# A change to a kernel

A Trainium2 kernel in Tile. Each change is traced through the code before it is run; then its result is given, and at the end why.

## The inputs

From the reference program:

~~~python
kernel_name = 'mk_gnn_resnorm_d1_gnn_r8_6c7342'
_drawn_inputs = setup_inputs
def setup_inputs(seed: int=0):
    np.random.seed(seed)
    _w = jnp.asarray
    def _rec_inputs():
        import jax
        import jax.numpy as jnp
        _gk = jax.random.key(seed)
        x = -0.0005121 + 1.001 * jax.random.normal(jax.random.fold_in(_gk, 1), (12500, 64), jnp.float32)
        _s = jax.random.randint(jax.random.fold_in(_gk, 2), (100000,), 0, 12500, jnp.int32)
        _d = jax.random.randint(jax.random.fold_in(_gk, 3), (100000,), 0, 12500, jnp.int32)
        _loop = jnp.arange(12500, dtype=jnp.int32)
        src = jnp.concatenate([_s, _d, _loop])
        dst = jnp.concatenate([_d, _s, _loop])
        _o = jnp.argsort(dst, stable=True)
        src = src[_o]
        dst = dst[_o]
        edge_attr_32 = 0.000216709 + 1.00012 * jax.random.normal(jax.random.fold_in(_gk, 12), (212500, 32), jnp.float32)
        return (x, src, dst, edge_attr_32)
    x, src, dst, edge_attr_32 = _rec_inputs()
    def _L0_gnn_setup():
        import jax, jax.numpy as jnp
        import numpy as np
        N_NODES = 6250
        N_EDGES = 100000
        D_NODE = 64
        D_EDGE = 32
        D_HID = 128
        def _mlp(x, W1, b1, W2, b2):
            return jax.nn.relu(x @ W1 + b1) @ W2 + b2
        key = jax.random.key(seed)
        ks = jax.random.split(key, 12)
        inp = {'nodes': jax.random.normal(ks[0], (N_NODES, D_NODE), dtype=jnp.float32), 'row': jax.random.randint(ks[1], (N_EDGES,), 0, N_NODES, dtype=jnp.int32), 'col': jax.random.randint(ks[2], (N_EDGES,), 0, N_NODES, dtype=jnp.int32), 'edge_features': jax.random.normal(ks[3], (N_EDGES, D_EDGE), dtype=jnp.float32)}
        d_in_msg = 2 * D_NODE + D_EDGE
        inp['mW1'] = jax.random.normal(ks[4], (d_in_msg, D_HID), dtype=jnp.float32) / np.sqrt(d_in_msg)
        inp['mb1'] = jnp.zeros((D_HID,), dtype=jnp.float32)
        inp['mW2'] = jax.random.normal(ks[5], (D_HID, D_NODE), dtype=jnp.float32) / np.sqrt(D_HID)
        inp['mb2'] = jnp.zeros((D_NODE,), dtype=jnp.float32)
        d_in_upd = 2 * D_NODE
        inp['uW1'] = jax.random.normal(ks[6], (d_in_upd, D_HID), dtype=jnp.float32) / np.sqrt(d_in_upd)
        inp['ub1'] = jnp.zeros((D_HID,), dtype=jnp.float32)
        inp['uW2'] = jax.random.normal(ks[7], (D_HID, D_NODE), dtype=jnp.float32) / np.sqrt(D_HID)
        inp['ub2'] = jnp.zeros((D_NODE,), dtype=jnp.float32)
        return inp
    _L0_gnn_all = _L0_gnn_setup()
    _L0_gnn_in = {k: v for k, v in _L0_gnn_all.items() if k in ('mW1', 'mb1', 'mW2', 'mb2', 'uW1', 'ub1', 'uW2', 'ub2')}
    del _L0_gnn_all
    return {'x': x, 'src': src, 'dst': dst, 'edge_attr_32': edge_attr_32, 'L0_gnn_mW1': _L0_gnn_in['mW1'], 'L0_gnn_mb1': _L0_gnn_in['mb1'], 'L0_gnn_mW2': _L0_gnn_in['mW2'], 'L0_gnn_mb2': _L0_gnn_in['mb2'], 'L0_gnn_uW1': _L0_gnn_in['uW1'], 'L0_gnn_ub1': _L0_gnn_in['ub1'], 'L0_gnn_uW2': _L0_gnn_in['uW2'], 'L0_gnn_ub2': _L0_gnn_in['ub2']}
def setup_inputs(seed=0):
    import zlib
    import numpy as np
    out = dict(_drawn_inputs(seed))
    spreads = {'L0_gnn_mb1': (0.0, 0.1),
     'L0_gnn_mb2': (0.0, 0.1),
     'L0_gnn_ub1': (0.0, 0.437),
     'L0_gnn_ub2': (0.0, 0.358)}
    factors = {}
    for name, (base, spread) in spreads.items():
        noise = np.random.default_rng([zlib.crc32(name.encode()), seed]).standard_normal(out[name].shape)
        drawn = base * np.exp(spread * noise) if base else spread * noise
        out[name] = jnp.asarray(drawn.astype(out[name].dtype))
    for name, factor in factors.items():
        out[name] = (out[name] * factor).astype(out[name].dtype)
    return out
~~~

## The kernel

This version passes the check below.

~~~python
from contextlib import ExitStack
import numpy as np
import concourse.bass as bass
import concourse.tile as tile
from concourse import mybir
from concourse.masks import make_identity
from concourse._compat import with_exitstack
F32 = mybir.dt.float32
BF16 = mybir.dt.bfloat16
I32 = mybir.dt.int32
U8 = mybir.dt.uint8
AF = mybir.ActivationFunctionType
ALU = mybir.AluOpType
ET = mybir.EngineType
PSUM = bass.MemoryType.PSUM
DRAM = bass.MemoryType.DRAM
P = 128
N = 12500
E = 212500
D = 64
DE = 32
H = 128
EPS = 1e-5
W = 32
TG = 3
GE = TG * P
G = (E + GE - 1) // GE
SB = 4
AHEAD = 16
RING = AHEAD + 4
BLOCKS = 3
NW = 2 * SB
NH = 3
NT = (E + P - 1) // P
NP = N + 44
CH = 512
NEAR_NODES = 1024
BITS = 16
NEAR_GROUPS = 24
SHORT = 10
TIMES = 4
EVERY = 4
BEGIN = 18
VCOLS = 64
def tiles_of(g):
    n = min(GE, E - g * GE)
    return [min(P, n - j * P) for j in range((n + P - 1) // P)]
def plan():
    import math
    def least(g):
        q = min(1.0, g * GE / E)
        return g * GE * N / E - 6.0 * math.sqrt((E - N) * q * (1 - q)) * N / E - 6
    chunks, b = [], 0
    for e in [c * CH for c in range(1, N // CH + 1)] + [N]:
        n = e - b
        chunks.append((b, *((P, n // P) if n % P == 0 else (n // 2, 2)),
                       next((g for g in range(G) if least(g) >= e), G)))
        b = e
    return chunks
PLAN = plan()
class Own:
    def __init__(self, nc, ctx):
        def on(name, *shape, of=nc.sbuf_tensor):
            return ctx.enter_context(of(name, list(shape), F32)).ap()
        self.s = [on(f"own_s{i}", P, TG, D + W) for i in range(RING)]
        self.st = [on(f"own_st{i}", P, SB * GE) for i in range(BLOCKS)]
        self.wm = [on(f"own_wm{i}", P, H) for i in range(NW)]
        self.h = [on(f"own_h{i}", P, TG, H) for i in range(NH)]
        self.ident = on("own_ident", P, P)
        self.one = on("own_one", P, 1)
        self.at = (nc.sbuf_base + 31) // 32 * 32
        self.xc = on("own_xc", P, NP)
        self.ps = [[on(f"own_ps{i}{k}", P, 512, of=nc.psum_tensor) for k in range(3)]
                   for i in range(2)]
@with_exitstack
def ordered(ctx: ExitStack, tc: tile.TileContext, a, own, ok):
    nc = tc.nc
    x, out = a["x"], a["out"]
    const = ctx.enter_context(tc.tile_pool(name="const", bufs=1))
    xwp = ctx.enter_context(tc.tile_pool(name="xw", bufs=2))
    iop = ctx.enter_context(tc.tile_pool(name="iota_ps", bufs=1, space=PSUM))
    ups = ctx.enter_context(tc.tile_pool(name="upd_ps", bufs=1, space=PSUM))
    early = ctx.enter_context(ExitStack())
    temp = early.enter_context(tc.tile_pool(name="temp", bufs=1))
    ident, wm = own.ident, own.wm
    xc = own.xc[: D + 2]
    xc_bytes = own.xc.bitcast(U8)
    src_sb = const.tile([P, NT], I32, name="src_sb")
    first = AHEAD * TG
    nc.sync.dma_start(src_sb[:, :first], a["src"][:, :first])
    loads, places_by, copy_by, relu_by, sums_by, wm_by, turn_by = ({} for _ in range(7))
    efs_by, hidden_by = {}, {}
    columned = {g: i for i, g in enumerate(range(BEGIN + EVERY, G - SHORT, EVERY))}
    def after(first, *others):
        tc.declare_no_dep(first.ins, group="quiet", reason="waits for the last of a step")
        for i in others:
            tc.add_manual_dep(
                first.ins, i.ins.name,
                mybir.DependencyInfo(mybir.DependencyClass.Sync, mybir.DependencyReason.DATA),
                reason="the kernel's own rings",
            )
        return first
    def gather(g):
        s = own.s[g % RING]
        loads[g] = [
            nc.gpsimd.indirect_dma_start(
                out=s[:p, j, :D], out_offset=None, in_=x[:, :],
                in_offset=bass.IndirectOffsetOnAxis(
                    ap=src_sb[:p, g * TG + j : g * TG + j + 1], axis=0),
            )
            for j, p in enumerate(tiles_of(g)) if j or g not in columned
        ]
        for i in loads[g]:
            after(i, *([turn_by[g - RING]] if g >= RING else []))
    iota_i = const.tile([P, W], F32, name="iota_i")
    nc.gpsimd.iota(iota_i, pattern=[[1, W]], base=0, channel_multiplier=0,
                   allow_small_or_imprecise_dtypes=True)
    ident_t = const.tile([P, P], F32, name="ident_t")
    make_identity(nc, ident_t)
    for g in range(AHEAD):
        gather(g)
    ones = const.tile([P, P], F32, name="ones")
    nc.vector.memset(ones, 1.0)
    eps = const.tile([P, 1], F32, name="eps")
    nc.vector.memset(eps, EPS)
    zero = const.tile([P, NP // P], F32, name="zero")
    nc.vector.memset(zero, 0.0)
    nc.vector.tensor_copy(ident, ident_t)
    nc.vector.memset(own.one, 1.0)
    iota = iop.tile([P, W], F32, name="iota")
    nc.vector.tensor_copy(iota, iota_i)
    nc.vector.memset(xc[:, N:], 0.0)
    first_i = temp.tile([P, G], I32, name="first_i")
    nc.sync.dma_start(first_i, a["firsts"].to_broadcast([P, G]))
    dlc_i = temp.tile([P, G * TG], I32, name="dlc_i")
    nc.sync.dma_start(dlc_i, a["dst_cols"])
    nc.sync.dma_start(xc[D : D + 1, :].rearrange("o (p n) -> o p n", p=P), zero)
    nc.sync.dma_start(xc[D + 1 :, :].rearrange("o (p n) -> o p n", p=P), ones[:, : NP // P])
    w1b = const.tile([D + 2, H], F32, name="w1b")
    nc.vector.memset(w1b[D : D + 1, :], 0.0)
    nc.scalar.dma_start(w1b[:D, :], a["mW1"][D : 2 * D, :])
    nc.scalar.dma_start(w1b[D + 1 :, :], a["mb1"][None, :])
    nc.scalar.dma_start(xc[:D, :NEAR_NODES], a["xT"][:, :NEAR_NODES])
    wm_loads = [
        [nc.sync.dma_start(t[:D, :], a["mW1"][:D, :]),
         nc.sync.dma_start(t[D + W :, :], a["mW1"][2 * D :, :])] for t in wm
    ]
    def bit(k):
        nodes = [NEAR_NODES + (N - NEAR_NODES) * i // BITS for i in (k, k + 1)]
        tiles = [first + (NT - first) * i // BITS for i in (k, k + 1)]
        nc.sync.dma_start(src_sb[:, slice(*tiles)], a["src"][:, slice(*tiles)])
        nc.sync.dma_start(xc[:D, slice(*nodes)], a["xT"][:, slice(*nodes)])
    halves = [(0, G // 2), (G // 2, G)]
    firsts_f = [own.ps[0][k][:, : g1 - g0] for k, (g0, g1) in enumerate(halves)]
    for f, (g0, g1) in zip(firsts_f, halves):
        nc.vector.tensor_copy(f, first_i[:, g0:g1])
    high = temp.tile([1, G], F32, name="high")
    nc.vector.memset(high, float(N - 1))
    nc.vector.memset(high[:, :NEAR_GROUPS], float(NEAR_NODES - W))
    start_f = temp.tile([1, G], F32, name="start_f")
    for f, (g0, g1) in zip(firsts_f, halves):
        nc.vector.tensor_scalar(start_f[:, g0:g1], f[0:1, :], 0.0, None, ALU.max)
    nc.vector.tensor_tensor(start_f, start_f, high, ALU.min)
    start_i = const.tile([1, G], I32, name="start_i")
    nc.vector.tensor_copy(start_i, start_f)
    dlc = const.tile([P, G * TG], F32, name="dlc")
    nc.vector.tensor_copy(dlc, dlc_i)
    for f, (g0, g1) in zip(firsts_f, halves):
        part = dlc[:, g0 * TG : g1 * TG].rearrange("p (g j) -> p g j", j=TG)
        nc.vector.tensor_tensor(
            part, part, f.unsqueeze(2).to_broadcast([P, g1 - g0, TG]), ALU.subtract)
    w2t = const.tile([D, H], F32, name="w2t")
    nc.scalar.dma_start(w2t, a["mW2T"])
    b2 = const.tile([D, 1], F32, name="b2")
    nc.scalar.dma_start(b2, a["mb2"][:, None])
    u1s = const.tile([D, H], F32, name="u1s")
    nc.scalar.dma_start(u1s, a["uW1"][D:, :])
    ux = const.tile([D + 1, H], F32, name="ux")
    nc.scalar.dma_start(ux[:D, :], a["uW1"][:D, :])
    ub1 = const.tile([H, 1], F32, name="ub1")
    nc.scalar.dma_start(ub1, a["ub1"][:, None])
    u2 = const.tile([H, D], F32, name="u2")
    nc.scalar.dma_start(u2, a["uW2"])
    u2b = const.tile([P, D], F32, name="u2b")
    nc.scalar.dma_start(u2b, a["ub2"][None, :].to_broadcast([P, D]))
    wps = ups.tile([H, CH], F32, name="u_ps").rearrange("p (n h) -> p n h", n=4)
    nc.tensor.matmul(wps[:, 0], w2t, u1s, start=True, stop=True)
    nc.tensor.matmul(wps[0:1, 1], b2, u1s, start=True, stop=True)
    wc = const.tile([H, H], F32, name="wc")
    nc.vector.tensor_copy(wc, wps[:, 0])
    nc.vector.tensor_copy(ux[D : D + 1, :], wps[0:1, 1])
    off = temp.tile([P, G * TG], F32, name="off")
    valid = temp.tile([P, 2], F32, name="valid")
    nc.vector.tensor_scalar(off, dlc, 0.0, 0.0, ALU.is_ge, ALU.add, accum_out=valid[:, 0:1])
    nc.vector.tensor_scalar(off, dlc, W - 1.0, 0.0, ALU.is_le, ALU.add, accum_out=valid[:, 1:2])
    low = temp.tile([1, G], F32, name="low")
    opens = [0, *(closes for *_, closes in PLAN)]
    for (base, *_), g0, g1 in zip([*PLAN, (N,)], opens, [*opens[1:], G]):
        if g0 < g1:
            nc.vector.memset(low[:, g0:g1], float(base))
    wrong = temp.tile([1, 2, G], F32, name="wrong")
    nwrong = temp.tile([1, 1], F32, name="nwrong")
    for f, (g0, g1) in zip(firsts_f, halves):
        nc.vector.tensor_tensor(wrong[:, 0, g0:g1], f[0:1, :], low[:, g0:g1], ALU.is_lt)
        nc.vector.tensor_tensor(wrong[:, 1, g0:g1], f[0:1, :], high[:, g0:g1], ALU.is_gt)
    nc.vector.tensor_reduce(nwrong, wrong, mybir.AxisListType.XY, ALU.add)
    vps = ups.tile([H, CH], F32, name="u_ps")
    for i in range(2):
        nc.tensor.matmul(vps[0:1, 0:1], ones[:, 0:1], valid[:, i : i + 1], start=i == 0,
                         stop=i == 1)
    nv = temp.tile([1, 1], F32, name="nv")
    nc.vector.tensor_tensor(nv, vps[0:1, 0:1], nwrong, ALU.subtract)
    nc.vector.tensor_scalar(ok, nv, float(E + P * G * TG), None, ALU.is_equal)
    agg = const.tile([P, NP], F32, name="agg")
    nc.vector.memset(agg, 0.0)
    early.close()
    up = ctx.enter_context(tc.tile_pool(name="upd", bufs=2))
    ixp = ctx.enter_context(tc.tile_pool(name="index", bufs=3))
    starts, xws, indices, columns_by = {}, {}, {}, {}
    def inputs(b):
        if b * SB >= G:
            return
        c0, c1 = b * SB * GE, min(E, (b + 1) * SB * GE)
        efs_by[b] = nc.sync.dma_start(own.st[b % BLOCKS][D + W :, : c1 - c0], a["efT"][:, c0:c1])
        after(efs_by[b], *([hidden_by[(b - BLOCKS + 1) * SB - 1]] if b >= BLOCKS else []))
    def columns(g):
        t, c = own.st[g // SB % BLOCKS], (g % SB) * GE
        return t, c, sum(tiles_of(g))
    def places(b):
        g, n = b * SB, min(SB, G - b * SB)
        if n <= 0:
            return
        _, v = nc.values_load_multi_w_load_instructions(
            start_i[0:1, g : g + n], engines=[ET.DVE], min_val=0, max_val=N - 1,
            skip_runtime_bounds_check_because="they were clamped to the nodes on the chip",
        )
        xw = xwp.tile([D + 2, SB, W], F32, name="xw")
        for i in range(n):
            starts[g + i] = v[i]
            nc.vector.tensor_copy(xw[:, i, :], xc[:, bass.ds(v[i], W)])
        xws[b] = xw, n
    def windows(b, wp, own_bank=True):
        xw, n = xws.pop(b)
        did = nc.tensor.matmul(wp[: n * W, :], xw[:, :n, :], w1b, start=True, stop=True)
        def copies():
            for i in range(n):
                g = b * SB + i
                c = nc.vector.tensor_copy(wm[g % NW][D : D + W, :], wp[i * W : (i + 1) * W, :])
                after(c, *([did] if own_bank else []), *([hidden_by[g - NW]] if g >= NW else []))
                wm_by[g] = c
        return did, copies
    def onehot(g):
        if g >= G:
            return
        places_by[g] = nc.vector.tensor_tensor(
            own.s[g % RING][:, :, D:], iota.unsqueeze(1).to_broadcast([P, TG, W]),
            dlc[:, g * TG : (g + 1) * TG].unsqueeze(2).to_broadcast([P, TG, W]), ALU.is_equal,
        )
        after(places_by[g], *([sums_by[g - RING]] if g >= RING else []))
    def turn(g, ps):
        s = own.s[g % RING]
        xt = ps[0][: D + W, :GE]
        did = [
            nc.tensor.transpose(xt[:, j * P : j * P + p], s[:p, j, :], ident[:p, :p])
            for j, p in enumerate(tiles_of(g))
        ]
        def copy(step):
            t, c, n = columns(g)
            turn_by[g] = step
            whole = [(slice(D + W), slice(n))]
            apart = [(slice(D, D + W), slice(P)), (slice(D + W), slice(P, n))]
            copies = [
                after(nc.scalar.activation(t[r, c : c + n][:, m], xt[r, m], AF.Copy), step)
                for r, m in (apart if g in columned else whole)
            ]
            if g >= BLOCKS * SB:
                after(copies[0], hidden_by[g - BLOCKS * SB])
            copy_by[g] = copies
            return copies
        return did, [*loads.pop(g), places_by[g]], copy
    def hidden(g, ps):
        t, c, n = columns(g)
        sizes = tiles_of(g)
        pre = ps[1][:, : TG * H].rearrange("p (j h) -> p j h", h=H)
        did = [
            nc.tensor.matmul(pre[:p, j, :], t[:, c + j * P : c + j * P + p], wm[g % NW],
                             start=True, stop=True)
            for j, p in enumerate(sizes)
        ]
        needs = [*copy_by[g], *columns_by.get(g, {}).values(), wm_by[g], efs_by[g // SB],
                 *(wm_loads[g] if g < NW else ())]
        def relu(step):
            hidden_by[g] = step
            h = own.h[g % NH]
            if len(set(sizes)) == 1:
                relu_by[g] = [nc.scalar.activation(h, pre, AF.Relu)]
            else:
                relu_by[g] = [nc.scalar.activation(h[:p, j, :], pre[:p, j, :], AF.Relu)
                              for j, p in enumerate(sizes)]
            for i in relu_by[g]:
                after(i, step, *([sums_by[g - NH]] if g >= NH else []))
            return relu_by[g]
        return did, needs, relu
    def sums(g, ps):
        h, s = own.h[g % NH], own.s[g % RING]
        sizes = tiles_of(g)
        sg = ps[2][:, : TIMES * W].rearrange("p (t w) -> p t w", w=W)
        counted = ps[2][0:1, TIMES * W :][:, :W]
        did = []
        for j, p in enumerate(sizes):
            did.append(nc.tensor.matmul(
                sg, h[:p, j, :],
                s[:p, j, D:].unsqueeze(1).to_broadcast([p, TIMES, W]),
                start=j == 0, stop=j == len(sizes) - 1))
        for j, p in enumerate(sizes):
            did.append(nc.tensor.matmul(counted, own.one[:p], s[:p, j, D:],
                                        start=j == 0, stop=j == len(sizes) - 1))
        def add(step):
            sums_by[g] = step
            at = bass.ds(starts.pop(g), W)
            return [
                after(nc.vector.tensor_tensor(agg[:, at], sg[:, 0, :], agg[:, at], ALU.add), step),
                after(nc.vector.tensor_tensor(xc[D : D + 1, at], counted,
                                              xc[D : D + 1, at], ALU.add), step),
            ]
        return did, [*relu_by[g], *copy_by[g]], add
    def update(base, p, n):
        rows, q = slice(base, base + p * n), p * n
        def load():
            xin = up.tile([P, 4, D], F32, name="xin")
            nc.sync.dma_start(xin[:p, :n], x[rows, :].rearrange("(p n) d -> p n d", p=p))
            return xin
        def first(xin):
            u_ps = ups.tile([H, CH], F32, name="u_ps")
            nc.tensor.matmul(u_ps[:, :q], wc, agg[:, rows], start=True, stop=False)
            nc.tensor.matmul(u_ps[:, :q], ux, xc[: D + 1, rows], start=False, stop=True)
            u = up.tile([H, CH], F32, name="u")
            nc.scalar.activation(u[:, :q], u_ps[:, :q], AF.Relu, bias=ub1)
            nc.vector.tensor_tensor(xin[:p, :n], xin[:p, :n],
                                    u2b[:p].unsqueeze(1).to_broadcast([p, n, D]), ALU.add)
            return xin, u
        def second(xu):
            xin, u = xu
            o_ps = ups.tile([H, CH], F32, name="u_ps")[:, : 4 * D].rearrange(
                "p (n d) -> p n d", n=4)
            for k in range(n):
                nc.tensor.matmul(o_ps[:p, k], u[:, k:q:n], u2, start=True, stop=True)
            y = up.tile([P, 4, D], F32, name="y")
            nc.vector.tensor_tensor(y[:p, :n], o_ps[:p, :n], xin[:p, :n], ALU.add)
            stats = up.tile([P, 4, nc.vector.BN_STATS_DIM], F32, name="stats")
            mv = up.tile([P, 4, nc.vector.BN_AGGR_DIM], F32, name="mv")
            for k in range(n):
                nc.vector.bn_stats(stats[:p, k], y[:p, k])
                nc.vector.bn_aggr(mv[:p, k], stats[:p, k])
            rstd = up.tile([P, 4], F32, name="rstd")
            nc.scalar.activation(rstd[:p, :n], mv[:p, :n, 1], AF.Sqrt, bias=eps[:p])
            return y, mv, rstd
        def third(ymr):
            y, mv, rstd = ymr
            nc.vector.reciprocal(rstd[:p, :n], rstd[:p, :n])
            o = up.tile([P, 4, D], F32, name="o")
            for k in range(n):
                nc.vector.tensor_scalar(
                    o[:p, k], y[:p, k], mv[:p, k, 0:1], rstd[:p, k : k + 1],
                    ALU.subtract, ALU.mult,
                )
            nc.sync.dma_start(out[rows, :].rearrange("(p n) d -> p n d", p=p), o[:p, :n])
        return [load, first, second, third]
    def indexes(i):
        if i < len(columned):
            t = (BEGIN + (i + 1) * EVERY) * TG
            raw = ixp.tile([1, P], I32, name="raw")
            nc.sync.dma_start(raw, a["src_rows"][t : t + 1, :])
            indices[i] = raw, ixp.tile([1, P], I32, name="index")
    def addresses(i):
        if i < len(columned):
            raw, index = indices[i]
            nc.vector.tensor_scalar(index, raw, 4.0, float(own.at), ALU.mult, ALU.add)
    def fetch(k):
        i, n = divmod(k - BEGIN, EVERY)
        if not 0 <= i < len(columned):
            return
        if n == 0:
            indexes(i + 1)
        if n == EVERY - 1:
            addresses(i + 1)
        g = BEGIN + (i + 1) * EVERY
        t, first_c, _ = columns(g)
        to, by = t.bitcast(U8), columns_by.setdefault(g, {})
        for engine, b, e in ((ET.DVE, 0, VCOLS), (ET.Activation, VCOLS, P)):
            c0, c1 = (b + (e - b) // EVERY * m for m in (n, n + 1))
            _, v = nc.values_load_multi_w_load_instructions(
                indices[i][1][0:1, c0:c1], engines=[engine],
                min_val=own.at, max_val=own.at + 4 * (N - 1),
                skip_runtime_bounds_check_because="a source is one of the nodes",
            )
            for c, at in zip(range(c0, c1), v):
                o = to[:D, 4 * (first_c + c) : 4 * (first_c + c + 1)]
                x_at = xc_bytes[:D, bass.ds(at - own.at, 4)]
                if engine == ET.DVE:
                    by[engine] = nc.vector.tensor_copy(o, x_at)
                else:
                    by[engine] = nc.scalar.activation(o, x_at, AF.Copy)
                after(by[engine], *([hidden_by[g - BLOCKS * SB]] if n == 0 and c == b else []))
    waiting = [(closes, update(base, p, n)) for base, p, n, closes in PLAN]
    now = []
    def step_update(g):
        nonlocal now
        if not now and waiting and waiting[0][0] <= g:
            steps = waiting.pop(0)[1]
            now = [steps[0](), *steps[1:]]
        elif now:
            got = now[1](now[0])
            now = [got, *now[2:]] if len(now) > 2 else []
    users = {part: [[], []] for part in (turn, hidden, sums)}
    def step(*work):
        parts, used = [], []
        for part, g in work:
            ps, old = own.ps[g % 2], users[part][g % 2]
            parts.append((part, g, *part(g, ps)))
            used += old
        did = [i for p in parts for i in p[2]]
        after(did[0], *used, *(i for p in parts for i in p[3]))
        copies = None
        for part, g, *_ in parts:
            if part is sums:
                for b in [b for b in xws if (b - 1) * SB <= g][:1]:
                    last, copies = windows(b, own.ps[g % 2][2][:, (TIMES + 1) * W :][:, :H])
                    did.append(last)
        for i in did[:-1]:
            tc.no_tile_sem_insts.add(i.ins.name)
            tc.add_to_no_dep_group("quiet", i.ins)
        for part, g, _, _, follow in parts:
            if part is sums:
                step_update(g)
            users[part][g % 2] = follow(did[-1])
            if part is sums and copies:
                copies()
                users[part][g % 2] += [wm_by[b * SB + i] for i in range(min(SB, G - b * SB))]
    inputs(0)
    inputs(1)
    places(0)
    windows(0, ups.tile([H, CH], F32, name="u_ps")[:, :H], False)[1]()
    onehot(0)
    onehot(1)
    indexes(0)
    addresses(0)
    made = summed = 0
    for k in range(G):
        if k < BITS:
            bit(k)
        if k % SB == 2:
            inputs(k // SB + 2)
        if k % SB == 1:
            places(k // SB + 1)
        if k < G - SHORT:
            step((turn, k), *([(hidden, k - 2)] if k > 1 else []),
                 *([(sums, k - 4)] if k > 3 else []))
            made, summed = max(0, k - 1), max(0, k - 3)
        else:
            step((turn, k))
            for _ in range(2):
                if summed < made:
                    step((sums, summed))
                    summed += 1
            for _ in range(2):
                if made <= k:
                    step((hidden, made))
                    made += 1
        onehot(k + 2)
        fetch(k)
        if k + AHEAD < G:
            gather(k + AHEAD)
    while summed < G:
        step((sums, summed))
        summed += 1
    while now or waiting:
        step_update(G)
R = 4
FULL = E // (P * R)
TAIL = E - FULL * R * P
LOAD = 4
NEAR = 3
ROWS = (N + P + P - 1) // P * P
SUMS = H + 1
CHUNKS = [(c * P * R, P, R) for c in range(N // (P * R))]
REST = N - len(CHUNKS) * P * R
CHUNKS.append((N - REST, REST // 2, 2))
assert REST % 2 == 0 and REST // 2 <= P and 0 < TAIL < P
@with_exitstack
def unordered(ctx: ExitStack, tc: tile.TileContext, a, own):
    nc = tc.nc
    x, out, src, dst = a["x"], a["out"], a["src"], a["dst_cols"]
    mW1, mb1, uW1 = a["mW1"], a["mb1"], a["uW1"]
    const = ctx.enter_context(tc.tile_pool(name="zconst", bufs=1))
    dram = ctx.enter_context(tc.tile_pool(name="zdram", bufs=1, space=DRAM))
    NF = FULL * R
    src_sb = const.tile([P, NF + 1], I32, name="zsrc_sb")
    nc.sync.dma_start(src_sb, src)
    dst_sb = const.tile([P, NF + 1], I32, name="zdst_sb")
    nc.scalar.dma_start(dst_sb, dst[:, : NF + 1])
    w1ab = const.tile([D + 1, 2, H], F32, name="w1ab")
    nc.sync.dma_start(w1ab[:D], mW1[0 : 2 * D, :].rearrange("(s k) h -> k s h", s=2))
    nc.vector.memset(w1ab[D : D + 1, 0, :], 0.0)
    nc.sync.dma_start(w1ab[D : D + 1, 1, :], mb1[None, :])
    w1c = const.tile([DE, H], F32, name="w1c")
    nc.sync.dma_start(w1c, mW1[2 * D :, :])
    w2 = const.tile([H, D], F32, name="w2")
    nc.sync.dma_start(w2, a["mW2"])
    b2 = const.tile([1, D], F32, name="zb2")
    nc.sync.dma_start(b2, a["mb2"][None, :])
    u1 = const.tile([D, 2, H], F32, name="u1")
    nc.sync.dma_start(u1, uW1.rearrange("(s k) h -> k s h", s=2))
    u1b = const.tile([H, 1], F32, name="u1b")
    nc.sync.dma_start(u1b, a["ub1"][:, None])
    u2 = const.tile([H, D], F32, name="zu2")
    nc.sync.dma_start(u2, a["uW2"])
    u2b = const.tile([1, D], F32, name="zu2b")
    nc.sync.dma_start(u2b, a["ub2"][None, :])
    xT_sb = own.xc[: D + 1, :N]
    nc.vector.memset(xT_sb[D : D + 1, :], 1.0)
    nc.scalar.dma_start(xT_sb[:D, :], a["xT"])
    ident = const.tile([P, P], F32, name="zident")
    make_identity(nc, ident)
    ones = const.tile([P, P], F32, name="zones")
    nc.vector.memset(ones, 1.0)
    eps = const.tile([P, 1], F32, name="zeps")
    nc.vector.memset(eps, EPS)
    before = const.tile([P, P], F32, name="before")
    nc.gpsimd.affine_select(
        before, ones, pattern=[[-1, P]], base=0, channel_multiplier=1,
        compare_op=ALU.is_gt, fill=0.0,
    )
    spare = const.tile([P, 1], F32, name="spare")
    nc.gpsimd.iota(spare, pattern=[[0, 1]], base=N, channel_multiplier=1,
                   allow_small_or_imprecise_dtypes=True)
    dst_f = const.tile([P, NF + 1], F32, name="zdst_f")
    away = const.tile([P, NF + 1], F32, name="away")
    nc.vector.tensor_copy(dst_f, dst_sb)
    nc.vector.tensor_scalar(away, dst_f, -1.0, spare, ALU.mult, ALU.add)
    tables = [dram.tile([ROWS, SUMS], F32, name=f"sums{r}") for r in range(R)]
    per = ROWS // P
    part = per // 3
    assert part * 3 == per
    with tc.tile_pool(name="zero", bufs=1) as zp:
        zero = zp.tile([P, part * SUMS], F32, name="zzero")
        nc.vector.memset(zero, 0.0)
        for t in tables:
            flat = t.rearrange("(p a) w -> p (a w)", p=P)
            for k in range(3):
                nc.sync.dma_start(flat[:, k * part * SUMS : (k + 1) * part * SUMS], zero)
    by_src = dram.tile([N, H], F32, name="by_src")
    by_dst = dram.tile([N, H], F32, name="zby_dst")
    with tc.tile_pool(name="nodes", bufs=3) as np_, tc.tile_pool(
        name="znodes_ps", bufs=1, space=PSUM
    ) as nps:
        for base, p, n in CHUNKS:
            s = np_.tile([P, R, H], F32, name="za")
            d = np_.tile([P, R, H], F32, name="zb")
            ps = nps.tile([P, R, 2, H], F32, name="zps")
            for k in range(n):
                nc.tensor.matmul(
                    ps[:p, k].rearrange("p s h -> p (s h)"), xT_sb[:, base + k : base + p * n : n],
                    w1ab.rearrange("k s h -> k (s h)"), start=True, stop=True,
                )
            nc.vector.tensor_copy(s[:p, :n], ps[:p, :n, 0, :])
            nc.scalar.activation(d[:p, :n], ps[:p, :n, 1, :], AF.Copy)
            rows = slice(base, base + p * n)
            nc.sync.dma_start(by_src[rows, :].rearrange("(p n) h -> p n h", p=p), s[:p, :n])
            nc.scalar.dma_start(by_dst[rows, :].rearrange("(p n) h -> p n h", p=p), d[:p, :n])
    with tc.tile_pool(name="zef", bufs=3) as efp, tc.tile_pool(
        name="zgather", bufs=NEAR + 2
    ) as gp, tc.tile_pool(name="zedge", bufs=3) as ep, tc.tile_pool(
        name="zedge_ps", bufs=2, space=PSUM
    ) as eps_:
        ef_tiles = {}
        gathered = {}
        span = LOAD * R * P
        def load(b):
            c0, c1 = b * span, min(E, (b + 1) * span)
            if c0 < c1:
                t = efp.tile([DE, span], F32, name="ef_t")
                nc.sync.dma_start(t[:, : c1 - c0], a["efT"][:, c0:c1])
                ef_tiles[b] = t
        def tiles(g):
            return (R, P) if g < FULL else (1, TAIL)
        def gather(g):
            m, p = tiles(g)
            s = gp.tile([P, R, H], F32, name="zs")
            d = gp.tile([P, R, H], F32, name="zd")
            for j in range(m):
                t = g * R + j
                for o, table, idx in ((s, by_src, src_sb), (d, by_dst, dst_sb)):
                    nc.gpsimd.indirect_dma_start(
                        out=o[:p, j, :], out_offset=None, in_=table[:, :],
                        in_offset=bass.IndirectOffsetOnAxis(ap=idx[:p, t : t + 1], axis=0),
                    )
            gathered[g] = s, d
        def edges(g):
            m, p = tiles(g)
            t0 = g * R
            row = eps_.tile([P, R, P], F32, name="row", tag="zps")
            same = ep.tile([P, R, P], F32, name="same")
            sums = ep.tile([P, R, SUMS], F32, name="sums")
            earlier = ep.tile([P, R], F32, name="earlier")
            unused = ep.tile([P, P], F32, name="unused")
            rows_to = ep.tile([P, R], I32, name="rows_to")
            go = ep.tile([P, R], F32, name="go")
            for j in range(m):
                nc.tensor.transpose(
                    row[:p, j, :p], dst_f[:p, t0 + j : t0 + j + 1].to_broadcast([p, p]),
                    ident[:p, :p],
                )
            for j in range(m):
                col = dst_f[:p, t0 + j : t0 + j + 1]
                nc.vector.scalar_tensor_tensor(
                    same[:p, j, :p], row[:p, j, :p], col, ones[:p, :p],
                    op0=ALU.is_equal, op1=ALU.mult, accum_out=sums[:p, j, H:SUMS],
                )
                nc.vector.scalar_tensor_tensor(
                    unused[:p, :p], row[:p, j, :p], col, before[:p, :p],
                    op0=ALU.is_equal, op1=ALU.mult, accum_out=earlier[:p, j : j + 1],
                )
            nc.vector.scalar_tensor_tensor(
                go[:p, :m], earlier[:p, :m], 0.0, away[:p, t0 : t0 + m],
                op0=ALU.is_gt, op1=ALU.mult,
            )
            nc.vector.tensor_tensor(rows_to[:p, :m], go[:p, :m], dst_f[:p, t0 : t0 + m], ALU.add)
            hp = eps_.tile([P, R, H], F32, name="hp", tag="zps")
            t = ef_tiles[g // LOAD]
            for j in range(m):
                c = (g % LOAD) * R * P + j * P
                nc.tensor.matmul(hp[:p, j, :], t[:, c : c + p], w1c, start=True, stop=True)
            s, d = gathered.pop(g)
            pre = ep.tile([P, R, H], F32, name="zpre")
            nc.vector.tensor_tensor(pre[:p, :m], hp[:p, :m], s[:p, :m], ALU.add)
            nc.vector.tensor_tensor(pre[:p, :m], pre[:p, :m], d[:p, :m], ALU.add)
            h = ep.tile([P, R, H], F32, name="zh")
            nc.scalar.activation(h[:p, :m], pre[:p, :m], AF.Relu)
            sp = eps_.tile([P, R, H], F32, name="sp", tag="zps")
            for j in range(m):
                nc.tensor.matmul(sp[:p, j, :], same[:p, j, :p], h[:p, j, :], start=True, stop=True)
            nc.scalar.activation(sums[:p, :m, :H], sp[:p, :m], AF.Copy)
            for j in range(m):
                nc.gpsimd.indirect_dma_start(
                    out=tables[j][:, :],
                    out_offset=bass.IndirectOffsetOnAxis(ap=rows_to[:p, j : j + 1], axis=0),
                    in_=sums[:p, j, :], in_offset=None, compute_op=ALU.add,
                )
        load(0)
        load(1)
        for g in range(NEAR):
            gather(g)
        for g in range(FULL + 1):
            if g % LOAD == 0:
                load(g // LOAD + 2)
            if g + NEAR <= FULL:
                gather(g + NEAR)
            edges(g)
    with tc.tile_pool(name="zupd", bufs=2) as up, tc.tile_pool(
        name="zupd_in", bufs=2
    ) as ip, tc.tile_pool(name="zupd_ps", bufs=2, space=PSUM) as ups:
        for base, p, n in CHUNKS:
            rows = slice(base, base + p * n)
            q = p * n
            tab = ip.tile([P, R, R, SUMS], F32, name="tab")
            for r in range(R):
                eng = nc.sync if r % 2 else nc.scalar
                eng.dma_start(
                    tab[:p, r, :n], tables[r][rows, :].rearrange("(p n) w -> p n w", p=p)
                )
            xin = ip.tile([P, R, D], F32, name="zxin")
            nc.sync.dma_start(xin[:p, :n], x[rows, :].rearrange("(p n) d -> p n d", p=p))
            nc.vector.tensor_tensor(tab[:p, 0, :n], tab[:p, 0, :n], tab[:p, 1, :n], ALU.add)
            nc.vector.tensor_tensor(tab[:p, 2, :n], tab[:p, 2, :n], tab[:p, 3, :n], ALU.add)
            nc.vector.tensor_tensor(tab[:p, 0, :n], tab[:p, 0, :n], tab[:p, 2, :n], ALU.add)
            hT_ps = ups.tile([H, P * R], F32, name="hT_ps", tag="zps")
            cT_ps = ups.tile([1, P * R], F32, name="cT_ps", tag="zps")
            for k in range(n):
                nc.tensor.transpose(hT_ps[:, k * p : (k + 1) * p], tab[:p, 0, k, :H], ident[:p, :p])
                nc.tensor.transpose(cT_ps[:, k * p : (k + 1) * p], tab[:p, 0, k, H:SUMS],
                                    ident[:p, :p])
            hT = up.tile([H, P * R], F32, name="hT")
            nc.scalar.activation(hT[:, :q], hT_ps[:, :q], AF.Copy)
            cT = up.tile([1, P * R], F32, name="cT")
            nc.vector.tensor_copy(cT[:, :q], cT_ps[:, :q])
            ag_ps = ups.tile([D, P * R], F32, name="ag_ps", tag="zps")
            nc.tensor.matmul(ag_ps[:, :q], w2, hT[:, :q], start=True, stop=False)
            nc.tensor.matmul(ag_ps[:, :q], b2, cT[:, :q], start=False, stop=True)
            ag = up.tile([D, P * R], F32, name="ag")
            nc.vector.tensor_copy(ag[:, :q], ag_ps[:, :q])
            xk = up.tile([D, P * R], F32, name="xk")
            for k in range(n):
                nc.vector.tensor_copy(xk[:, k * p : (k + 1) * p],
                                      xT_sb[:D, base + k : base + q : n])
            u_ps = ups.tile([H, P * R], F32, name="zu_ps", tag="zps")
            nc.tensor.matmul(u_ps[:, :q], u1[:, 0, :], xk[:, :q], start=True, stop=False)
            nc.tensor.matmul(u_ps[:, :q], u1[:, 1, :], ag[:, :q], start=False, stop=True)
            u = up.tile([H, P * R], F32, name="zu")
            nc.scalar.activation(u[:, :q], u_ps[:, :q], AF.Relu, bias=u1b)
            o_ps = ups.tile([P, R, D], F32, name="o_ps", tag="zps")
            for k in range(n):
                nc.tensor.matmul(o_ps[:p, k], u[:, k * p : (k + 1) * p], u2,
                                 start=True, stop=False)
                nc.tensor.matmul(o_ps[:p, k], ones[:1, :p], u2b, start=False, stop=True)
            y = up.tile([P, R, D], F32, name="zy")
            nc.vector.tensor_tensor(y[:p, :n], o_ps[:p, :n], xin[:p, :n], ALU.add)
            stats = up.tile([P, R, nc.vector.BN_STATS_DIM], F32, name="zstats")
            mv = up.tile([P, R, nc.vector.BN_AGGR_DIM], F32, name="zmv")
            for k in range(n):
                nc.vector.bn_stats(stats[:p, k], y[:p, k])
                nc.vector.bn_aggr(mv[:p, k], stats[:p, k])
            rstd = up.tile([P, R], F32, name="zrstd")
            nc.scalar.activation(rstd[:p, :n], mv[:p, :n, 1], AF.Sqrt, bias=eps[:p])
            nc.vector.reciprocal(rstd[:p, :n], rstd[:p, :n])
            o = up.tile([P, R, D], F32, name="zo")
            for k in range(n):
                nc.vector.tensor_scalar(
                    o[:p, k], y[:p, k], mv[:p, k, 0:1], rstd[:p, k : k + 1],
                    ALU.subtract, ALU.mult,
                )
            nc.sync.dma_start(out[rows, :].rearrange("(p n) d -> p n d", p=p), o[:p, :n])
@with_exitstack
def gnn_layer(ctx: ExitStack, nc, a):
    own = Own(nc, ctx)
    tc = ctx.enter_context(tile.TileContext(nc))
    flag = ctx.enter_context(tc.tile_pool(name="flag", bufs=1))
    ok = flag.tile([1, 1], I32, name="ok")
    with tc.manual_schedule():
        ordered(tc, a, own, ok)
    good = nc.values_load(ok[0:1, 0:1], min_val=0, max_val=1,
                          skip_runtime_bounds_check_because="a comparison's result")
    with tc.If(good == 0):
        with tc.manual_schedule():
            unordered(tc, a, own)
def kernel(**inputs):
    import concourse.bacc as bacc
    from concourse.bass_utils import run_bass_kernel_spmd
    v = {k.removeprefix("L0_gnn_"): np.asarray(a) for k, a in inputs.items()}
    x, ef = v["x"], v["edge_attr_32"]
    def padded(d, n, fill):
        return np.concatenate([d, np.full(n - len(d), fill, d.dtype)])
    arrays = {
        "x": x,
        "xT": x.T,
        "src": padded(v["src"], NT * P, 0).reshape(NT, P).T,
        "src_rows": padded(v["src"], NT * P, 0).reshape(NT, P),
        "dst_cols": padded(v["dst"], G * TG * P, -1).reshape(G * TG, P).T,
        "firsts": v["dst"][::GE].reshape(1, G),
        "efT": ef.T,
        "mW2T": v["mW2"].T,
    }
    for k in ("mW1", "mb1", "mW2", "mb2", "uW1", "ub1", "uW2", "ub2"):
        arrays[k] = v[k]
    nc = bacc.Bacc("TRN2", target_bir_lowering=False, num_devices=1)
    given, args = {}, {}
    for k, a in arrays.items():
        given[f"in_{k}"] = a = np.ascontiguousarray(a)
        args[k] = nc.dram_tensor(f"in_{k}", a.shape, mybir.dt.from_np(a.dtype),
                                 kind="ExternalInput").ap()
    args["out"] = nc.dram_tensor("out", (N, D), F32, kind="ExternalOutput").ap()
    gnn_layer(nc, args)
    r = run_bass_kernel_spmd(nc, [given], core_ids=[0])
    return r.results[0]["out"]
~~~

## The check

Each version is built for the chip and then run in the instruction-level simulator with its race detector on. The run must end, and the outputs must be finite and agree with the reference within bounds. A version can fail by a data race, a semaphore race, a deadlock, NaN or inf, wrong values, a read of memory that it has not written, or a refusal by the build. The simulator fills memory that was never written with NaN and refuses most reads of bytes that still belong to an earlier tile. Tile gives a tile its slot at its first write; tiles of one tag take their slots in the order in which the code first writes them, while other ready work may be reordered; a deadlock over slots is found when the kernel is built. The race detector takes semaphore waits and drains, with what follows from them, as order. Queue order serves between TensorE's matmuls and transposes, except in the row-tile case below; on another engine it does not order a compute instruction's write after an earlier compute instruction's read, whatever the distance. It also counts as data races, when nothing orders them, two engines on one PSUM bank and 32-partition quadrant, reads included; two matmuls from different row tiles of one tiling mode into one bank and quadrant; and two Pool instructions in which different Q7 cores both read or both write the same 16 partitions, the cores being counted from each operand's start partition. A wait on an engine's compute instruction covers its earlier compute instructions. Most reads of SBUF or PSUM bytes last written under another tensor's name are refused, padding included.

## Change 1, to the kernel above

~~~diff
--- before.py
+++ after.py
@@ -39,9 +39,11 @@
 NEAR_GROUPS = 24
 SHORT = 10
 TIMES = 4
-EVERY = 4
 BEGIN = 18
-VCOLS = 64
+VCOLS = (8, 12)
+ACOLS = (12, 8)
+COLS = sum(VCOLS + ACOLS)
+SPAN = 8
 def tiles_of(g):
     n = min(GE, E - g * GE)
     return [min(P, n - j * P) for j in range((n + P - 1) // P)]
@@ -58,6 +60,9 @@
         b = e
     return chunks
 PLAN = plan()
+COPIED = []
+while BEGIN - (-P * (len(COPIED) + 1) // COLS) < G - SHORT:
+    COPIED.append(BEGIN - (-P * (len(COPIED) + 1) // COLS))
 class Own:
     def __init__(self, nc, ctx):
         def on(name, *shape, of=nc.sbuf_tensor):
@@ -90,7 +95,7 @@
     nc.sync.dma_start(src_sb[:, :first], a["src"][:, :first])
     loads, places_by, copy_by, relu_by, sums_by, wm_by, turn_by = ({} for _ in range(7))
     efs_by, hidden_by = {}, {}
-    columned = {g: i for i, g in enumerate(range(BEGIN + EVERY, G - SHORT, EVERY))}
+    columned = set(COPIED)
     def after(first, *others):
         tc.declare_no_dep(first.ins, group="quiet", reason="waits for the last of a step")
         for i in others:
@@ -215,7 +220,7 @@
     nc.vector.memset(agg, 0.0)
     early.close()
     up = ctx.enter_context(tc.tile_pool(name="upd", bufs=2))
-    ixp = ctx.enter_context(tc.tile_pool(name="index", bufs=3))
+    ixp = ctx.enter_context(tc.tile_pool(name="index", bufs=2))
     starts, xws, indices, columns_by = {}, {}, {}, {}
     def inputs(b):
         if b * SB >= G:
@@ -367,41 +372,46 @@
             nc.sync.dma_start(out[rows, :].rearrange("(p n) d -> p n d", p=p), o[:p, :n])
         return [load, first, second, third]
     def indexes(i):
-        if i < len(columned):
-            t = (BEGIN + (i + 1) * EVERY) * TG
-            raw = ixp.tile([1, P], I32, name="raw")
-            nc.sync.dma_start(raw, a["src_rows"][t : t + 1, :])
-            indices[i] = raw, ixp.tile([1, P], I32, name="index")
+        n = min(SPAN * COLS, P * len(COPIED) - i * SPAN * COLS)
+        if n > 0:
+            indices[i] = ixp.tile([1, SPAN * COLS], I32, name="index")
+            nc.sync.dma_start(indices[i][:, :n], a["src_copied"][:, i * SPAN * COLS :][:, :n])
     def addresses(i):
-        if i < len(columned):
-            raw, index = indices[i]
-            nc.vector.tensor_scalar(index, raw, 4.0, float(own.at), ALU.mult, ALU.add)
+        if i in indices:
+            t = indices[i][:, : min(SPAN * COLS, P * len(COPIED) - i * SPAN * COLS)]
+            nc.vector.tensor_scalar(t, t, 4.0, float(own.at), ALU.mult, ALU.add)
     def fetch(k):
-        i, n = divmod(k - BEGIN, EVERY)
-        if not 0 <= i < len(columned):
+        i, n = divmod(k - BEGIN, SPAN)
+        if i < 0:
             return
         if n == 0:
             indexes(i + 1)
-        if n == EVERY - 1:
+        if n == SPAN - 2:
             addresses(i + 1)
-        g = BEGIN + (i + 1) * EVERY
-        t, first_c, _ = columns(g)
-        to, by = t.bitcast(U8), columns_by.setdefault(g, {})
-        for engine, b, e in ((ET.DVE, 0, VCOLS), (ET.Activation, VCOLS, P)):
-            c0, c1 = (b + (e - b) // EVERY * m for m in (n, n + 1))
+        c0 = (k - BEGIN) * COLS
+        for engine, count in [*((ET.DVE, c) for c in VCOLS), *((ET.Activation, c) for c in ACOLS)]:
+            count = min(count, P * len(COPIED) - c0)
+            if count <= 0:
+                return
+            b = c0 - i * SPAN * COLS
             _, v = nc.values_load_multi_w_load_instructions(
-                indices[i][1][0:1, c0:c1], engines=[engine],
+                indices[i][0:1, b : b + count], engines=[engine],
                 min_val=own.at, max_val=own.at + 4 * (N - 1),
                 skip_runtime_bounds_check_because="a source is one of the nodes",
             )
-            for c, at in zip(range(c0, c1), v):
-                o = to[:D, 4 * (first_c + c) : 4 * (first_c + c + 1)]
+            for q, at in zip(range(c0, c0 + count), v):
+                g, c = COPIED[q // P], q % P
+                t, first_c, _ = columns(g)
+                o = t.bitcast(U8)[:D, 4 * (first_c + c) : 4 * (first_c + c + 1)]
                 x_at = xc_bytes[:D, bass.ds(at - own.at, 4)]
+                by = columns_by.setdefault(g, {})
+                new = engine not in by
                 if engine == ET.DVE:
                     by[engine] = nc.vector.tensor_copy(o, x_at)
                 else:
                     by[engine] = nc.scalar.activation(o, x_at, AF.Copy)
-                after(by[engine], *([hidden_by[g - BLOCKS * SB]] if n == 0 and c == b else []))
+                after(by[engine], *([hidden_by[g - BLOCKS * SB]] if new else []))
+            c0 += count
     waiting = [(closes, update(base, p, n)) for base, p, n, closes in PLAN]
     now = []
     def step_update(g):
@@ -744,7 +754,7 @@
         "x": x,
         "xT": x.T,
         "src": padded(v["src"], NT * P, 0).reshape(NT, P).T,
-        "src_rows": padded(v["src"], NT * P, 0).reshape(NT, P),
+        "src_copied": np.concatenate([v["src"][g * GE :][:P] for g in COPIED])[None],
         "dst_cols": padded(v["dst"], G * TG * P, -1).reshape(G * TG, P).T,
         "firsts": v["dst"][::GE].reshape(1, G),
         "efT": ef.T,
~~~

### Trace

1. The diff, hunk by hunk.
- Constants: `EVERY` goes. `VCOLS = (8, 12)`, `ACOLS = (12, 8)`, `COLS` = 40, `SPAN` = 8.
- `COPIED`: entry m (from 1) is 18 + ceil(128m/40), kept while below `G - SHORT` = 554 − 10 = 544.
- `columned = set(COPIED)`: feeds `gather` and `turn`.
- Pool `index`: `bufs` 3 to 2, tag `raw` gone, tag `index` becomes [1, 320] int32.
- `indexes` and `addresses`: a DMA from `src_copied`, then scaling in place.
- `fetch`: 40 columns a trip in four register loads, and a new rule for the wait on `hidden_by`.
- Host: `src_copied` replaces `src_rows`.

2. `COPIED` by hand. m=1: ceil(3.2) = 4, group 22. Then 25, 28, 31, 34, 38. The last needs ceil(3.2m) ≤ 525, so m = 164 and group 543. That is 164 groups and 20992 columns. Group 543 starts at edge 208512, so its slice `[:P]` is full and the host array is [1, 20992]. Entry q holds the source of edge `COPIED[q // P] * GE + q % P`, which is column `q % P` of tile 0, as `o` addresses it. `columned` is only tested with `in`, which a set serves.

3. Are a group's columns traced before `hidden` reads `columns_by`? The last column of entry m is 128m − 1, fetched at k = 18 + floor((128m − 1)/40) = 18 + ceil(3.2m) − 1 = g − 1. For group 22 that is column 127 at k = 21. For group 543 it is column 20991 at k = 542. `hidden(g)` is traced at k = g + 2. For 543 it is traced in the short branch: `made` = 542 on entry at k = 544, so 542 and 543 are both made there. `columns_by.get(g, {}).values()` then holds the last copy of each engine, and a wait on an engine's compute instruction covers its earlier compute instructions. The read is ordered.

4. Does `hidden_by[g - BLOCKS * SB]` exist when asked for? The first column of entry m is 128(m − 1), at k0 = 18 + floor(3.2(m − 1)). Group 22 has k0 = 18. Group 25 has column 128 at k0 = 21. Group 34 has column 512 at k0 = 30. Group 38 has column 640 at k0 = 34. So k0 = g − 4, and g − 12 = k0 − 8, while `hidden_by` is filled up to k0 − 2. The key is there.

5. Overwrite of `own.st`. Group g − 12 has the same block `g // SB % BLOCKS` and the same column offset, and its `hidden` matmuls are the earlier readers. `new = engine not in by` puts the wait on each engine's first copy into each group.
- Trip k = 21 covers columns 120–159. DVE takes 120–127 (group 22) and 128–139 (group 25, new, waits on `hidden_by[13]`). ACT takes 140–159 (group 25, new, waits).
- Trip k = 24 covers 240–279. DVE takes 240–247, then 248–259, crossing into group 28 at 256, where the wait is added. ACT starts group 28 at 260 and waits.
- Later copies on that engine stand behind the waiting one in a FIFO queue.
- The earlier writers of those bytes (DVE or ACT copies for g − 12) are in `needs` of `hidden(g − 12)`, so write after write follows through the same wait.
- `turn`'s `apart` writes rows 64–95 of columns 0–127 and rows 0–95 of columns 128 and up. The `efT` load writes rows 96 and up. Both are disjoint from rows 0–63 of columns 0–127.

6. The index tiles. n = min(320, 20992 − 320i). Spans 0–64 are full. Span 65 has 192 columns, span 66 gives n < 0 and is skipped, and `addresses` skips it by `i in indices`.
- Span 65 starts at k = 18 + 520 = 538. It is loaded at k = 530 and scaled at k = 536.
- At k = 542, c0 = 20960 and b = 160. The counts are 8, 12, 12, then 0 and `return`. The largest index read is 191, inside the written and scaled part.
- At k = 543 and later, `count <= 0` returns before `indices[i]` is touched.
- For k < 18, `divmod` gives i < 0 and returns.
- Each span is scaled once: span 0 in the prologue, span i + 1 at n = 6.

7. Two slots for tag `index`. Tile i + 1 is first written at k = 18 + 8i, when tile i − 1 has had its last read traced at k − 1. Two tiles are live, which matches `bufs=2`. The DMA on the sync queue waits for DVE and ACT register loads traced earlier. Those loads wait only on earlier-traced work, so no cycle forms. Later sync DMAs are merely delayed.

8. Are the register loads ordered against the slot's reuse and the scaling? `indices[i]` is a pool tile. None of these instructions goes through `after` or into the `quiet` group, so Tile tracks DMA write, then `tensor_scalar`, then loads, then release. The slot is now refilled by a DMA straight after the loads, so safety rests on the release depending on all accessors, loads included. Whether a DVE load following an in-place DVE write gets its own wait is Tile's matter; the read-after-write dependency is on a tracked tile.

9. In-place `tensor_scalar(t, t, 4.0, float(own.at), ...)`. Input and output are exactly the same range, int32 in SBUF from partition 0. The Trainium skill's page "VectorE: DVE Perf Modes" warns about partial overlap in two-port mode. An identical range has each port writing the element it read. The same page says integers are exact below 2^24. Here 4 × 12499 plus an address under 224 KiB stays below 280000, so the values are exact.

10. Registers. The old trip loaded 64/4 = 16 values per engine. The new trip loads 8 then 12 on DVE and 12 then 8 on ACT. Under `manual_schedule`, the copies of one load are traced before the next load on the same queue. The peak per load is therefore 12, below 16. DVE also holds the `starts` values, as many as before. If both loads were live together, the peak would be 20. The Trainium skill does not say how many registers an engine has. The traced order does not call for that overlap.

11. Space. The old pool was 2 tags × 3 × 512 B = 3072 B. The new one is 2 × 1280 B = 2560 B, which is smaller.

12. Reads of `xc`. The copies start at k = 18, and all `bit(k)` loads are traced by k = 15. Rows 0–63 of `xc` are not written again in `ordered`. The source offset `at - own.at` = 4 × src spans at most bytes 0–49999 of 50176.

13. Gathers. Columned groups skip j = 0 and keep two loads. The stale `s[:, 0, :D]` is still transposed but not copied out. The first columned group is 22 ≥ `RING` = 20, and it uses slot 2, which group 2 filled fully. Slots 0–19 are all written by groups 0–19, none of them columned, so no unwritten bytes are read. The transpose of g − 20 and the later gathers keep `turn_by[g - RING]`.

14. Weighing. No certain fault was found. The riskiest new access is the column write into `own.st` that crosses a group boundary inside one load. It is closed by `after(by[engine], *([hidden_by[g - BLOCKS * SB]] if new else []))`. The possible faults that remain are register pressure at build and the refill of an `index` slot after register loads. The forecast is that the version passes.

Verdict before the run: it passes the check (chance of passing: 85 in 100).

### Result

The version passed the check. It also gave the right result on a Trainium2 chip.

## Why change 1 passed

A near version read memory that it had not written, or went out of bounds:

~~~text
RuntimeError: Attempt to read data for sbuf tensor index_80948 (id: 431) accessed memory that's potentially conflicting with
  - index_78445 (line 377, id: 419)
~~~

From that version to this one:

~~~diff
--- before.py
+++ after.py
@@ -379,5 +379,5 @@
     def addresses(i):
         if i in indices:
-            t = indices[i]
+            t = indices[i][:, : min(SPAN * COLS, P * len(COPIED) - i * SPAN * COLS)]
             nc.vector.tensor_scalar(t, t, 4.0, float(own.at), ALU.mult, ALU.add)
     def fetch(k):
~~~

The tightest place is the last span of the index ring. `COPIED` has 164 groups, so `src_copied` holds 20992 columns: 65 full spans of 320 and a span 65 of 192. `indexes` loads only `indices[i][:, :n]`, so columns 192–319 of that tile are never written under its name. With `bufs=2` they still hold the bytes of the tile that had the slot before.

The near version set `t = indices[i]`, so `tensor_scalar` read all 320 columns, 128 of them unwritten. The message shows this kind of fault: a read of `index_80948` met memory "potentially conflicting with" `index_78445`. These are likely the tiles of span 65 and span 63; the message does not give the spans. The rule comes from the check: most reads of bytes that still belong to an earlier tile are refused.

The passing version closes it with `t = indices[i][:, : min(SPAN * COLS, P * len(COPIED) - i * SPAN * COLS)]`, the same bound as the DMA's `n`. The register loads are clamped by `count = min(count, P * len(COPIED) - c0)`, so they stop at column 191.

On a chip the near version would likely have scaled stale values that no load reads (not run). The original kernel had no such tail: `raw` was [1, P] and filled whole.

The trace in hindsight. Step 6 decided it: span 65 has 192 columns, loaded at k = 530, scaled at k = 536, read up to index 191. It checked the loads but never quoted the slice in `addresses` as the guard, and step 14 ranked the `own.st` write as riskiest.

Step 4's "So k0 = g − 4" holds on a recount: group 31 starts at column 384, k0 = 27; group 41 starts at column 768, k0 = 37; group 54 starts at column 1280, k0 = 50. 

Step 8 rested on Tile's unseen tracking, step 10 on an unknown register count. The pass settles both: the build fitted and no race was reported.

To carry over. When a ring of pool tiles is filled in fixed spans and the last span is short, check that every reader of the tile, in-place scaling included, is sliced to the same count as the DMA that fills it.
